# A change to a kernel

A Trainium2 kernel in raw Bass. Each change is traced through the code before it is run; then its result is given, and at the end why.

## The inputs

From the reference program:

~~~python
kernel_name = 'mk_flamingo_gated_d1_seqx_r8_b656b7'
~~~

The reference program's inputs, by name, type and shape:

~~~text
x: float32 [32, 100, 256]
ctx_2048: float32 [32, 1444, 256]
g_xattn: float32 [1]
g_ffn: float32 [1]
L0_xattn_Wq: float32 [256, 256]
L0_xattn_bq: float32 [256]
L0_xattn_Wk: float32 [256, 256]
L0_xattn_bk: float32 [256]
L0_xattn_Wv: float32 [256, 256]
L0_xattn_bv: float32 [256]
L0_xattn_Wo: float32 [256, 256]
L0_xattn_bo: float32 [256]
L0_ffn_Wr: float32 [256, 12]
L0_ffn_br: float32 [12]
L0_ffn_w1: float32 [12, 256, 640]
L0_ffn_b1: float32 [12, 640]
L0_ffn_w2: float32 [12, 640, 256]
L0_ffn_b2: float32 [12, 256]
L0_ffn_Wp1: float32 [256, 128]
L0_ffn_bp1: float32 [128]
L0_ffn_Wp2: float32 [128, 1]
L0_ffn_bp2: float32 [1]
~~~

## The kernel

This version passes the check below. Parts that the changes do not touch are left out, as marked.

~~~python
import concourse.bass as bass
from concourse import mybir
from contextlib import ExitStack
F32 = mybir.dt.float32
F32R = mybir.dt.float32r
I32 = mybir.dt.int32
U32 = mybir.dt.uint32
ALU = mybir.AluOpType
ACT = mybir.ActivationFunctionType
AX = mybir.AxisListType
B, SQ, D, T = 32, 100, 256, 1444
NH, HD = 16, 16
KD = D // 128
NT = (T + 127) // 128
# ... lines 15 to 22 left out
SCALE = 1.0 / float(HD) ** 0.5
EPS = 1e-5
NE, TOPK, FF = 12, 3, 640
FM = FF // 128
RT = 128
WX = KD * FF + FM
# ... lines 29 to 38 stand in the diff
WIDE = NT * (B - 1) + 13
SINGLE = NT * (B - 2) + 6
# ... lines 41 to 46 stand in the diff
    return divmod(g - offset, NT) if 0 <= g - offset < NT * B else (None, None)
# ... lines 48 to 54 stand in the diff
def wait(eng, sem, value):
    if not isinstance(value, int) or value > 0:
        eng.wait_ge(sem, value)
def program(nc, x, ctxT, g_xattn, g_ffn, wqT, bq, wkT, bk, wvT, bv, woT, bo, wr, br,
            w1, b1, w2, b2, wp1, bp1, wp2, bp2, out):
    xs = nc.dram_tensor("rows_by_expert", [NE * REGION, XW], F32, kind="Internal").ap()
    ys = nc.dram_tensor("results_by_token", [1 + SLOTS + TILES * RT, D], F32, kind="Internal").ap()
    x1s = nc.dram_tensor("after_attention", [B, SQ, D], F32, kind="Internal").ap()
    qd = nc.dram_tensor("queries", [2, 32, 2 * KD, 4, SQ], F32, kind="Internal").ap()
    with ExitStack() as ctx:
        table = ctx.enter_context(nc.sbuf_tensor("table", [128, 3 * TILES + NE], I32))
        wexp = ctx.enter_context(nc.sbuf_tensor("wexp", [128, NE + 1], F32))
        first = (nc.sbuf_base + 31) // 32 * 32
        w_all = nc.alloc_sbuf_tensor_at("w_all", [128, NE, WW], F32, offset=first)
# ... lines 69 to 75 stand in the diff
        def sb(name, shape, dt=F32):
            return ctx.enter_context(nc.sbuf_tensor(name, shape, dt))
        def pb(name, shape):
            return ctx.enter_context(nc.psum_tensor(name, shape, F32))
        def sem(name):
            return ctx.enter_context(nc.semaphore(name))
# ... lines 82 to 98 left out
        ident = sb("ident", [128, 128])
        tri = sb("tri", [SQ, SQ])
        ones = sb("ones", [SQ, SQ])
        lower = sb("lower", [SQ, NE, NE])
        kth = sb("kth", [SQ, TOPK, NE])
        base = sb("base", [SQ, NE])
        slots_i = sb("slots_i", [SQ, TOPK, NE], I32)
        slots = sb("slots", [SQ, TOPK, NE])
        slot_of = sb("slot_of", [SQ, TOPK, NE])
        counts = sb("counts", [SQ, 2 * NE])
        half = sb("half", [SQ, 1])
        eps = sb("eps", [SQ, 1])
        zero = sb("zero_col", [128, 1])
# ... lines 112 to 130 stand in the diff
        rstd1 = sb("rstd1", [SQ, 2])
        xT_q = sb("xT_q", [128, KD, SQ])
# ... lines 133 to 139 left out
        x_res = sb("x_res", [SQ, D])
        x1 = sb("x1", [SQ, D])
        heads = x1
        stats2 = sb("stats2", [SQ, 6])
# ... lines 144 to 150 stand in the diff
        small = sb("small", [SQ, 16])
        pexp = sb("pexp", [SQ, NE])
# ... lines 153 to 156 left out
        onehot = sb("onehot", [SQ, TOPK, NE])
        picked = sb("picked", [SQ, TOPK, NE])
        topv = sb("topv", [SQ, TOPK])
# ... lines 160 to 168 left out
        small_ps = pb("small_ps", [128, 512])
# ... lines 170 to 192 left out
        small_done = sem("small_done")
        small_read = sem("small_read")
# ... lines 195 to 222 left out
        counted = sem("counted")
        scattered = sem("scattered")
        dve_own = sem("dve_own")
# ... lines 226 to 233 stand in the diff
        experts_in = sem("experts_in")
        N_WEIGHTS, N_CONST, ROW = 9, 8 + NE + TOPK, 76
        k0 = [128 * TPC * j for j in range(NC)]
        def stack_keys(eng, b, j, o, some):
            for q in some:
                dst = k_stack[b % 2][:, 4 * o + q, k0[j]:k0[j] + CW[j]].bitcast(F32)
# ... lines 240 to 259 stand in the diff
            def load_ctx(c):
                b, j = divmod(c, NC)
                wait(sp, ctx_split, c)
                sp.dma_start(ctx_raw[:, :, 0:CW[j]], ctxT[b][:, :, k0[j]:k0[j] + CW[j]]).then_inc(ctx_in, 16)
            def load_experts(some):
                for e in some:
                    sp.dma_start(w_all[:, e, 0:KD * FF].rearrange("p (k f) -> p k f", k=KD), w1[e]).then_inc(experts_in, 16)
                    sp.dma_start(w_all[:, e, KD * FF:WX], b1[e]).then_inc(experts_in, 16)
                    sp.dma_start(w_all[:, e, WX:WW].rearrange("p (m d) -> p m d", m=FM), w2[e]).then_inc(experts_in, 16)
# ... lines 269 to 281 left out
            for g in range(FIRST, LAST):
                b = batch_at(g, AT_NEG)
                if b is not None:
                    wait(sp, small_read, SMALL_NO["nm", b] + 1)
# ... lines 286 to 303 left out
                if b is not None:
# ... lines 305 to 308 left out
                    for e in range(2):
                        rows, cols = slice(HD * e, HD * e + HD), slice(SQ * e, SQ * e + SQ)
# ... lines 311 to 319 left out
                if b is not None and b + 1 < B:
                    wait(sp, small_done, SMALL_NO["xq", b] + 1)
                    sp.dma_start(x_in[:], x[b + 1]).then_inc(x_loaded, 16)
                b = batch_at(g, AT_POST - 8)
                if b is not None:
                    if b > 0:
                        sp.wait_ge(small_read, SMALL_NO["o", b - 1] + 1)
                    sp.dma_start(x_res[:], x[b]).then_inc(res_loaded, 16)
                b = batch_at(g, AT_POST + 4)
                if b is not None:
                    wait(sp, small_read, SMALL_NO["o", b] + 1)
                    sp.dma_start(x1s[b], x1[:]).then_inc(x1_stored, 16)
                if g == NT * B:
                    sp.wait_ge(v_done, NT * B)
# ... lines 334 to 337 left out
                    load_experts(range(0, 3))
                if g == NT * (B - 1) + AT_PV + 1:
# ... lines 340 to 356 stand in the diff
            pool.memset(ident[:], 0.0).then_inc(pool_setup, 1)
            pool.wait_ge(pool_setup, 1)
            pool.affine_select(out=ident[:], in_=ident[:], compare_op=ALU.not_equal, fill=1.0, base=0,
                               pattern=[[-1, 128]], channel_multiplier=1).then_inc(const_ready, 1)
# ... lines 361 to 363 left out
            def constants():
                pool.memset(tri[:], 1.0).then_inc(pool_setup, 1)
                pool.memset(lower[:], 1.0).then_inc(pool_setup, 1)
                pool.memset(ones[:], 1.0).then_inc(const_ready, 1)
                pool.wait_ge(pool_setup, 3)
                pool.affine_select(out=tri[:], in_=tri[:], compare_op=ALU.is_gt, fill=0.0, base=0,
                                   pattern=[[1, SQ]], channel_multiplier=-1).then_inc(const_ready, 1)
                pool.affine_select(out=lower[:], in_=lower[:], compare_op=ALU.is_gt, fill=0.0, base=0,
                                   pattern=[[1, NE], [-1, NE]], channel_multiplier=0).then_inc(const_ready, 1)
                for e in range(NE):
                    pool.memset(base[:, e:e + 1], float(e * REGION)).then_inc(const_ready, 1)
                for k in range(TOPK):
                    pool.memset(kth[:, k, :], float(k)).then_inc(const_ready, 1)
                pool.iota(slots_i[:], pattern=[[0, TOPK], [0, NE]], base=1,
                          channel_multiplier=1).then_inc(const_ready, 1)
                pool.memset(counts[:], 0.0).then_inc(counted, 1)
                pool.wait_ge(counted, 1)
            def split(c):
# ... lines 382 to 385 left out
                for k, cols in parts:
                    ins = pool.tensor_tensor(ctx_hi[:, c % 2, k, cols], ctx_raw[:, k, cols],
# ... lines 388 to 390 left out
                for k, cols in parts:
                    ins = pool.tensor_tensor(ctx_lo[:, c % 2, k, cols], ctx_raw[:, k, cols],
# ... lines 393 to 395 left out
            def inv_std(mv, rstd, ready):
                pool.tensor_tensor(rstd[:, 1:2], mv[:, 1:2], eps[:], ALU.add).then_inc(pool_own, 1)
# ... lines 398 to 400 left out
            for g in range(FIRST, LAST):
# ... lines 402 to 406 left out
                    constants()
                if g == NT * B - 6:
# ... lines 409 to 416 stand in the diff
                    inv_std(mv1, rstd1, rstd1_ready)
                b = batch_at(g, AT_POST - 6)
                if b is not None:
                    wait(pool, res_loaded, 16 * (b + 1))
                    wait(pool, const_row_ready, 1)
                    pool.tensor_tensor(x_res[:], x_res[:], const_row[:], ALU.add).then_inc(xconst_ready, 1)
                b = batch_at(g, AT_POST + 3)
                if b is not None:
                    wait(pool, mv2_ready, b + 1)
                    inv_std(mv2, rstd2, rstd2_ready)
                b = batch_at(g, AT_POST + 12)
# ... lines 428 to 437 stand in the diff
        def _(act):
            act.wait_ge(weights_in, 16 * N_WEIGHTS)
            act.activation(gate[:], gate_raw[:], ACT.Tanh).then_inc(gate_ready, 1)
            def exps(g, u):
# ... lines 442 to 444 left out
                n, tw = UH * (NT * b + i) + u, TW[i]
# ... lines 446 to 451 left out
            for p in range(2):
                row = k_stack[p][96:97, :, :].rearrange("p j t -> p (j t)").bitcast(F32)
                for i in range(2):
                    act.dma_start(row[:, ROW * ROW * i:ROW * ROW * (i + 1)],
                                  ones[0:ROW, 0:ROW]).then_inc(ones_rows, 16)
            for g in range(FIRST, LAST):
                b = batch_at(g, AT_POST)
                if b is not None:
                    wait(act, pv_done, visit_of(NT * (b + 1) - 1) + 1)
# ... lines 461 to 463 left out
                if b is not None:
                    wait(act, small_done, SMALL_NO["xq", b] + 1)
                    act.activation(xT_q[:].rearrange("p k s -> p (k s)"), small_ps[:, 0:KD * SQ],
                                   ACT.Copy).then_inc(small_read, 1)
                b = batch_at(g, AT_POST + 2)
                if b is not None:
# ... lines 470 to 475 stand in the diff
                    act.activation(xnT[:].rearrange("p k s -> p (k s)"), small_ps[:, 0:KD * SQ],
                                   ACT.Copy).then_inc(small_read, 1)
                b = batch_at(g, AT_NEG)
                if b is not None:
                    wait(act, small_done, SMALL_NO["nm", b] + 1)
                    wait(act, max_row_in, 16 * b)
                    act.activation(neg_max_rows[:], small_ps[0:NH, 0:SQ], ACT.Copy).then_inc(small_read, 1)
                exps(g, 1)
                b = batch_at(g, AT_XQ + 2)
                if b is not None:
                    wait(act, small_done, SMALL_NO["qt", b] + 1)
# ... lines 487 to 502 left out
                if b is not None:
# ... lines 504 to 506 left out
                    if b >= 2:
                        act.wait_ge(pv_done, visit_of(NT * (b - 2) + i) + 1)
# ... lines 509 to 526 left out
                    act.activation(ew[:], topv[:], ACT.Exp, bias=small[:, 3:4],
                                   accum_out=small[:, 4:5]).then_inc(ew_ready, 1)
                if g == NT * B:
# ... lines 530 to 536 stand in the diff
            def link(ins):
                own[0] += 1
                ins.then_inc(setup, 1)
                dve.wait_ge(setup, own[0])
            dve.wait_ge(kv_in, 32)
            for i in (1, 0):
                link(dve.tensor_copy(w_hi[:, i], w_kv[:, i]))
                link(dve.tensor_tensor(w_lo[:, i], w_kv[:, i], w_hi[:, i].bitcast(F32), ALU.subtract))
            dve.sem_inc(split_w, 1)
            def set_stack(p):
                dve.memset(q_stack[p][:].bitcast(F32), 0.0).then_inc(stack_ready, 1)
            def set_ones(p):
# ... lines 549 to 551 left out
                dve.sem_inc(v_ones_set, 1)
# ... lines 553 to 561 left out
            def then_chain(ins):
                n_chain[0] += 1
                ins.then_inc(dve_own, 1)
# ... lines 565 to 568 left out
            for g in range(FIRST, LAST):
# ... lines 570 to 572 left out
                if g == CONST_SLOT - 1:
                    dve.wait_ge(weights_in, 16 * N_WEIGHTS)
                    link(dve.tensor_copy(bv_wide[:, 0, :], bv_c[:, 0:1].broadcast_to([128, SQ])))
                    dve.tensor_copy(bv_wide[:, 1, :], bv_c[:, 1:2].broadcast_to([128, SQ])).then_inc(bias_ready, 1)
                if g == CONST_SLOT + 2:
                    set_stack(1)
                    set_ones(1)
                if g == CONST_SLOT + 4:
                    set_stack(2)
                    dve.memset(pv_ps[:], 0.0).then_inc(pv_zero, 1)
                    link(dve.memset(x_row[:], 0.0))
                    link(dve.memset(small[:], 0.0))
                maxes(g, 0)
                b = batch_at(g, AT_POST + 1)
# ... lines 587 to 592 stand in the diff
                    dve.tensor_tensor(heads[:].rearrange("p (h d) -> p h d", h=NH), u[:, :, 0:HD],
                                      inv_sum[:].unsqueeze(2).broadcast_to([SQ, NH, HD]),
                                      ALU.mult).then_inc(small_read, 1)
                b = batch_at(g, AT_POST + 3)
                if b is not None:
                    wait(dve, small_done, SMALL_NO["o", b] + 1)
                    wait(dve, xconst_ready, b + 1)
                    dve.scalar_tensor_tensor(x1[:], small_ps[0:SQ, 0:D], gate[0:SQ], x_res[:],
                                             ALU.mult, ALU.add).then_inc(small_read, 1)
                b = batch_at(g, AT_POST + 6)
                if b is not None:
                    wait(dve, small_done, SMALL_NO["lg", b] + 1)
                    dve.tensor_tensor(logits[:], small_ps[0:SQ, 0:NE], br_b[:], ALU.add).then_inc(small_read, 1)
# ... lines 606 to 614 left out
                if b is not None:
                    after_chain()
                    wait(dve, counted, b + 1)
# ... lines 618 to 622 left out
                if b is not None:
                    wait(dve, ew_ready, b + 1)
                    then_chain(dve.reciprocal(small[:, 5:6], small[:, 4:5]))
                    wait(dve, small_done, SMALL_NO["px", b] + 1)
                    dve.tensor_tensor(place[:], small_ps[0:SQ, 0:NE], base[:], ALU.add).then_inc(small_read, 1)
                b = batch_at(g, AT_POST + 11)
                if b is not None:
                    after_chain()
                    dve.tensor_reduce(chosen[:, NE:2 * NE], picked[:].rearrange("p k e -> p e k"),
                                      AX.X, ALU.add).then_inc(dve_own, 1)
# ... lines 633 to 635 left out
                if b is not None:
                    wait(dve, q_hi_ready, KD * (b + 1))
                    for o in range(KD):
                        ins = dve.scalar_tensor_tensor(
                            q_hl[:, 1, o, :], small_ps[:, o * SQ:o * SQ + SQ], bq_c[:, o:o + 1],
                            q_hl[:, 0, o, :].bitcast(F32), ALU.add, ALU.subtract)
                    ins.then_inc(small_read, 1)
                b = batch_at(g, AT_POST + 3)
                if b is not None:
                    wait(dve, small_read, SMALL_NO["o", b] + 1)
                    then_chain(dve.bn_stats(stats2[:], x1[:]))
                b = batch_at(g, AT_POST + 4)
# ... lines 648 to 655 stand in the diff
                    wait(dve, small_read, SMALL_NO["lg", b] + 1)
                    dve.tensor_reduce(small[:, 0:1], logits[:], AX.X, ALU.max,
                                      negate=True).then_inc(logits_ready, 1)
                b = batch_at(g, AT_POST + 7)
                if b is not None:
                    after_chain()
                    then_chain(dve.tensor_scalar(pr[:], pexp[:], small[:, 2:3], None, ALU.mult))
# ... lines 663 to 667 left out
                if b is not None:
# ... lines 669 to 671 left out
                    dve.tensor_scalar(small[:, 3:4], topv[:, 0:1], -1.0, None,
                                      ALU.mult).then_inc(topv_ready, 1)
# ... lines 674 to 726 left out
                if g == CONST_SLOT + 1:
# ... lines 728 to 731 left out
                    dve.sem_inc(small_read, 1)
                    dve.tensor_scalar(const_row[:], const_row[:], gate[0:SQ], None,
                                      ALU.mult).then_inc(const_row_ready, 1)
# ... lines 735 to 745 left out
                if b is not None:
                    wait(dve, rstd1_ready, b + 1)
                    wait(dve, mv1_ready, b + 1)
                    dve.tensor_scalar(x_in[:], x_in[:], mv1[:, 0:1], rstd1[:, 0:1], ALU.subtract,
                                      ALU.mult).then_inc(xln_ready, 1)
                b = batch_at(g, AT_POST + 8)
                if b is not None:
                    after_chain()
                    then_chain(dve.tensor_tensor(onehot[:], rank[:].unsqueeze(1).broadcast_to([SQ, TOPK, NE]),
                                                 kth[:], ALU.is_equal))
# ... lines 756 to 805 stand in the diff
                b, i = tile_at(g, AT_SCORE)
                if b is None:
                    return
                n = UH * (NT * b + i) + u
# ... lines 810 to 813 left out
                if n == UH * (WIDE - AT_SCORE):
                    pe.wait_ge(v_read, NT * B)
# ... lines 816 to 885 left out
            def small_job(kind, b):
                wait(pe, small_read, SMALL_NO[kind, b])
                bank = small_ps
# ... lines 889 to 910 left out
                if kind == "ut":
                    wait(pe, pv_read, b + 1)
                    for u in range(4):
                        ins = pe.transpose(bank[0:SQ, 128 * u:128 * u + 128], pv_out[:, u * SQ:u * SQ + SQ],
                                           ident[:])
                if kind == "at":
                    for k in range(KD):
                        ins = pe.transpose(bank[:, k * SQ:k * SQ + SQ], heads[:, 128 * k:128 * k + 128],
                                           ident[0:SQ, 0:SQ])
                if kind == "o":
                    for k in range(KD):
                        ins = pe.matmul(bank[0:SQ, 0:D], headsT[:, k, :], w_qo[:, 1, k, :],
                                        start=(k == 0), stop=(k == KD - 1))
# ... lines 924 to 930 stand in the diff
                        ins = pe.matmul(bank[0:SQ, 0:NE], xnT[:, k, :], wr_sb[:, k, :],
                                        start=(k == 0), stop=(k == KD - 1))
                if kind == "px":
                    wait(pe, chosen_ready, b + 1)
                    wait(pe, counted, b + 1)
                    if b == 0:
# ... lines 937 to 942 stand in the diff
                maxes(g, 0)
                values(g, 0)
                for kind, b in small_jobs(g):
                    if kind == "nm":
                        small_job(kind, b)
# ... lines 948 to 956 left out
                for kind, b in small_jobs(g):
                    if kind != "nm":
                        small_job(kind, b)
            pe.wait_ge(small_read, len(SMALL_NO))
# ... lines 961 to 967 stand in the diff
        def pb(name, shape):
            return ctx.enter_context(nc.psum_tensor(name, shape, F32))
        def sem(name):
            return ctx.enter_context(nc.semaphore(name))
        AHEAD, OUT, SLOTBUFS = 5, 4, 6
        PARTS, TPP = 5, B * SQ // 128
        STORES = [1, 2, 4, 6, 6, 6]
        sb("room_of_weights", [128, ROOM // 4 + (NE + 1) * D])
        ident = sb("ident2", [128, 128])
# ... lines 977 to 986 left out
        x1 = sb("x1_all", [128, TPP, D])
# ... lines 988 to 1004 left out
        xT_ps = pb("xT_ps", [128, KD * RT])
        h_ps = [pb(f"h_ps{c}", [128, 512]) for c in range(FM)]
        y_ps = [pb(f"y_ps{p}", [128, 512]) for p in range(2)]
# ... lines 1008 to 1013 stand in the diff
        xT_ready = sem("xT_ready")
        h_done = sem("h_done")
# ... lines 1016 to 1054 left out
        def _(pool):
            pool.memset(ident[:], 0.0).then_inc(own, 1)
            pool.memset(phi[:], 0.0).then_inc(always, 1)
            pool.iota(spare_i[:], pattern=[[128, TILES]], base=1 + SLOTS,
                      channel_multiplier=1).then_inc(consts, 1)
            pool.wait_ge(own, 1)
            pool.affine_select(out=ident[:], in_=ident[:], compare_op=ALU.not_equal, fill=1.0, base=0,
                               pattern=[[-1, 128]], channel_multiplier=1).then_inc(consts, 1)
# ... lines 1063 to 1065 left out
            pool.affine_select(out=of_batch[:], in_=of_batch[:], compare_op=ALU.is_ge, fill=0.0, base=0,
                               pattern=[[-4, B]], channel_multiplier=1).then_inc(own_pool, 1)
            pool.wait_ge(own_pool, 3)
            pool.affine_select(out=of_batch[:], in_=of_batch[:], compare_op=ALU.is_ge, fill=0.0, base=3,
                               pattern=[[4, B]], channel_multiplier=-1).then_inc(masks, 1)
            pool.wait_ge(masks, 1)
            pool.affine_select(out=to_rows[:], in_=to_rows[:], compare_op=ALU.is_ge, fill=0.0, base=0,
                               pattern=[[1, 128]], channel_multiplier=-4).then_inc(own_pool, 1)
            pool.wait_ge(own_pool, 4)
            pool.affine_select(out=to_rows[:], in_=to_rows[:], compare_op=ALU.is_ge, fill=0.0, base=3,
                               pattern=[[-1, 128]], channel_multiplier=4).then_inc(masks, 1)
            for t in range(TILES):
                stored_by(pool, t - 1)
                pool.wait_ge(y_read, t + 1)
                pool.indirect_dma_start(
                    out=ys, out_offset=bass.IndirectOffsetOnAxis(ap=slot[t % SLOTBUFS][:], axis=0),
                    in_=y_t[t % OUT][:], in_offset=None,
                    compute_op=ALU.add).then_inc(y_stored[t % OUT], 16)
            for p in range(OUT):
                pool.wait_ge(y_stored[p], 16 * len(range(p, TILES, OUT)))
        @block.sync
        def _(sp):
            def load_rows(t):
                row = sp.value_load(table[0:1, bass.ds(t + TILES, 1)], min_val=0, max_val=NE * REGION - RT)
                wait(sp, xT_done, t - AHEAD + 1)
                wait(sp, slot_ready, t - AHEAD + 1)
                sp.wait_ge(always, 1)
# ... lines 1093 to 1098 stand in the diff
                if t == NE:
                    sp.dma_start(wp1_sb[:], wp1).then_inc(loaded, 16)
                    sp.dma_start(bp1_c[:], bp1).then_inc(loaded, 16)
                    sp.dma_start(wp2_c[:], wp2).then_inc(loaded, 16)
                    sp.dma_start(bp2_c[:], bp2.partition_broadcast(B)).then_inc(loaded, 16)
                    sp.dma_start(gate_raw[:], g_ffn.partition_broadcast(128)).then_inc(loaded, 16)
                    sp.dma_start(x1[:], x1s.rearrange("b (q i) d -> (b q) i d", i=TPP)).then_inc(x1_in, 16)
            sp.wait_ge(w1_ready, TILES)
            sp.wait_ge(w2_ready, TILES)
            for p in range(OUT):
                sp.wait_ge(y_stored[p], 16 * len(range(p, TILES, OUT)))
            for i in range(PARTS):
                sp.dma_start(res[:, pieces[i], :], results[:, pieces[i], :]).then_inc(res_in[i], 16)
            for i in range(len(outs)):
                sp.wait_ge(final, i + 1)
                sp.dma_start(out.rearrange("b (q i) d -> (b q) i d", i=TPP)[:, outs[i], :],
                             x1[:, outs[i], :]).then_inc(stored, 16)
            sp.wait_ge(stored, 16 * len(outs))
        @block.scalar
# ... lines 1118 to 1123 stand in the diff
            def x_copy(t):
                act.wait_ge(xT_done, t + 1)
                wait(act, h_done, FM * t)
# ... lines 1127 to 1130 left out
            for t in range(TILES):
                for c in range(FM):
                    act.wait_ge(h_done, FM * t + c + 1)
# ... lines 1134 to 1136 left out
                    act.activation(hid[t % 2][:, c, :], h_ps[c][:, 0:RT], ACT.Relu,
                                   bias=w1_c[t % 2][:, KD * FF + c:KD * FF + c + 1]).then_inc(h_relu, 1)
                if on(t + 1):
                    x_copy(t + 1)
                if on(t + 2):
                    act.wait_ge(h_relu, FM * (t + 1))
# ... lines 1143 to 1155 left out
        def _(dve):
# ... lines 1157 to 1162 left out
            def places(t):
                column[t] = dve.value_load(table[0:1, bass.ds(t + 2 * TILES, 1)], min_val=0, max_val=NE)
                dve.wait_ge(x_in[t % AHEAD], 16 * (t // AHEAD + 1))
                wait(dve, slot_ready, t)
                of_rows = x_t[t % AHEAD][:, bass.ds(column[t] + D, 1)]
                dve.scalar_tensor_tensor(no_slot[:], of_rows, 0.0, spare[:, t:t + 1],
                                         ALU.is_equal, ALU.mult).then_inc(no_slot_ready, 1)
                dve.wait_ge(no_slot_ready, t + 1)
                stored_by(dve, t - SLOTBUFS)
# ... lines 1172 to 1177 stand in the diff
            dve.wait_ge(own, 1)
            dve.wait_ge(consts, 2)
            link(dve.tensor_copy(spare[:], spare_i[:]))
            link(dve.memset(b2_w[:, NE, :], 0.0))
            places(0)
            copy_w2(0)
            link(dve.tensor_tensor(b2_w[:, 0:NE, :], b2_w[:, 0:NE, :],
                                   wexp[:, 0:NE].unsqueeze(2).broadcast_to([128, NE, D]), ALU.mult))
            for t in range(TILES + 1):
                if on(t + 1):
                    places(t + 1)
                if on(t - 1):
# ... lines 1190 to 1192 left out
                    dve.scalar_tensor_tensor(
                        y_t[(t - 1) % OUT][:], y_ps[(t - 1) % 2][:, 0:D], wexp[:, bass.ds(column[t - 1], 1)],
                        b2_w[:, bass.ds(column[t - 1], 1), :].rearrange("p o d -> p (o d)"),
                        ALU.mult, ALU.add).then_inc(y_read, 1)
# ... lines 1197 to 1303 left out
~~~

## The check

Each version is built for the chip and then run in the instruction-level simulator with its race detector on. The run must end, and the outputs must be finite and agree with the reference within bounds. A version can fail by a data race, a semaphore race, a deadlock, NaN or inf, wrong values, a read of memory that it has not written, or a refusal by the build. The simulator fills memory that was never written with NaN and refuses most reads of bytes that still belong to an earlier tile.

## Change 1, to the kernel above

~~~diff
--- before.py
+++ after.py
@@ -29,10 +29,10 @@
 WW = WX + FM * D
 ROOM = (4 * NE * WW + 31) // 32 * 32
 TILES = (B * SQ * TOPK + NE * (RT - 1)) // RT
-REGION = B * SQ + RT
+REGION = B * SQ + 2 * RT
 XW = D + NE + 1
 SLOTS = B * SQ
-NCMP = (B * SQ + RT - 1) // RT
+FIRST_EXPERTS = 10
 AT_XQ, AT_MAX, AT_NEG, AT_SCORE, AT_PV, AT_POST = -5, 6, 18, 20, 21, 33
 FIRST, LAST = AT_XQ - 5, NT * (B - 1) + AT_POST + 13
 PROBS = 10
@@ -41,6 +41,7 @@
 SMALL = {AT_XQ: "xq", AT_XQ + 1: "qt", AT_NEG: "nm", AT_POST: "ut", AT_POST + 1: "at", AT_POST + 2: "o",
          AT_POST + 4: "xt", AT_POST + 5: "lg", AT_POST + 9: "px"}
 CONST_SLOT = 3
+PAD_SLOT = NT * (B - 1) + AT_PV + 11
 def batch_at(g, offset):
     return (g - offset) // NT if (g - offset) % NT == 0 and 0 <= g - offset < NT * B else None
 def tile_at(g, offset):
@@ -48,7 +49,7 @@
 def small_jobs(g):
     jobs = [(kind, batch_at(g, at)) for at, kind in SMALL.items() if batch_at(g, at) is not None]
     jobs.sort(key=lambda job: job[0] != "nm")
-    return jobs + [("const", 0)] * (g == CONST_SLOT)
+    return jobs + [("const", 0)] * (g == CONST_SLOT) + [("pads", 0)] * (g == PAD_SLOT)
 def visit_of(tile):
     return tile // 2 if tile < SINGLE else SINGLE // 2 + tile - SINGLE
 SMALL_NO = {job: n for n, job in enumerate(job for g in range(FIRST, LAST) for job in small_jobs(g))}
@@ -69,7 +70,7 @@
         b2_w = nc.alloc_sbuf_tensor_at("b2_w", [128, NE + 1, D], F32, offset=first + ROOM)
         attention(nc, x, ctxT, g_xattn, wqT, bq, wkT, bk, wvT, bv, woT, bo, wr, br,
                   xs, ys, x1s, qd, table, wexp, w_all, b2_w, w1, b1, w2, b2)
-        experts(nc, xs, ys, x1s, table, wexp, w_all, b2_w, g_ffn, wp1, bp1, wp2, bp2, out)
+        experts(nc, xs, ys, x1s, table, wexp, w_all, b2_w, g_ffn, w1, b1, w2, wp1, bp1, wp2, bp2, out)
 def attention(nc, x, ctxT, g_xattn, wqT, bq, wkT, bk, wvT, bv, woT, bo, wr, br,
               xs, ys, x1s, qd, table, wexp, w_all, b2_w, w1, b1, w2, b2):
     with ExitStack() as ctx:
@@ -112,19 +113,19 @@
         ctx_raw = sb("ctx_raw", [128, KD, 128 * TPC])
         tail = ctx_raw[:].rearrange("p k c -> p (k c)")
         zero_rows, ones_wide = tail[:, 0:XW], tail[0:SQ, 272:400]
-        tile_no_i, tile_no = tail[:, 400:400 + TILES].bitcast(I32), tail[:, 500:500 + TILES]
-        full_i, full = tail[:, 600:600 + NCMP].bitcast(I32), tail[:, 640:640 + NCMP]
+        tile_no_i, tile_no = tail[:, 400:401].bitcast(I32), tail[:, 401:402]
+        last_rows = [tail[0:SQ, 404 + XW * i:404 + XW * (i + 1)] for i in range(2)]
         q_stack[1] = sb("q_stack1", [97, NP, 2 * SQ], F32R)
         v_ones.append(sb("v_ones1", [128, NT, NH, VW]))
         w_kv = v_ones[1][:].rearrange("p t h v -> p (t h v)")[:, 0:2 * KD * D].rearrange(
             "p (i k o) -> p i k o", i=2, k=KD)
         probs = sb("probs", [128, PROBS, UH * SQ])
         room = probs[:].rearrange("p n q -> p (n q)")
-        totals, tmp, pad, ntiles, ends = (room[:, 32 * i:32 * i + n] for i, n in enumerate((2 * NE, NE, NE, NE, NE)))
-        t_exp, t_before, t_valid, t_row = (room[:, 192 + 96 * i:192 + 96 * i + TILES] for i in range(4))
-        more = room[:, 640:640 + NE * NCMP].rearrange("p (e c) -> p e c", e=NE)
-        past = room[:, 1024:1024 + TILES * NE].rearrange("p (t e) -> p t e", t=TILES)
-        skipped = room[:, 2560:2560 + TILES * NE].rearrange("p (t e) -> p t e", t=TILES)
+        totals, tmp, share, ntiles, ends = (room[:, 32 * i:32 * i + n] for i, n in enumerate((2 * NE, NE, NE, NE, NE)))
+        past = room[:, 160:160 + 2 * NE].rearrange("p (i e) -> p i e", i=2)
+        t_past = room[:, 192:194]
+        t_valid, t_offset = room[:, 194:195], room[:, 195:196]
+        t_cols = room[:, 196:199]
         x_in = sb("x_in", [SQ, D])
         stats1 = sb("stats1", [SQ, 6])
         mv1 = sb("mv1", [SQ, 2])
@@ -144,7 +145,6 @@
         mv2 = sb("mv2", [SQ, 2])
         rstd2 = sb("rstd2", [SQ, 2])
         x_row = sb("x_row", [SQ, XW])
-        xn = x_row[:, 0:D]
         xnT = sb("xnT", [128, KD, SQ])
         headsT = xnT
         logits = sb("logits", [SQ, NE])
@@ -226,8 +226,8 @@
         tail_consts = sem("tail_consts")
         tail_own = sem("tail_own")
         totals_done = sem("totals_done")
-        pad_ready = sem("pad_ready")
         table_ready = sem("table_ready")
+        table_done = sem("table_done")
         cleared = sem("cleared")
         res_cleared = sem("res_cleared")
         pool_own = sem("pool_own")
@@ -240,20 +240,23 @@
                 src = k_hl[32 * q:32 * q + 32, o, :, 0:CW[j]].bitcast(F32)
                 eng.dma_start(dst[0:64, :], src).then_inc(k_stacked[j][o], 16)
                 eng.dma_start(dst[64:96, :], src[:, 1, :]).then_inc(k_stacked[j][o], 16)
-        N_TAIL = 4
+        N_TAIL = 5
         results = ys[1:1 + SLOTS, :].rearrange("(p i) d -> p i d", p=128)
         def clear_pads(eng, some):
-            eng.wait_ge(pad_ready, 1)
+            eng.wait_ge(small_read, SMALL_NO["pads", 0] + 1)
+            eng.wait_ge(tail_consts, N_TAIL)
             for e in some:
                 row = eng.value_load(table[0:1, 3 * TILES + e:3 * TILES + e + 1], min_val=0,
-                                     max_val=NE * REGION - RT)
-                eng.dma_start(xs[bass.ds(row, RT), :].rearrange("(r p) d -> p r d", p=128),
-                              zero_rows.unsqueeze(1).broadcast_to([128, RT // 128, XW])).then_inc(cleared, 16)
+                                     max_val=NE * REGION - 2 * RT)
+                eng.dma_start(xs[bass.ds(row, 2 * RT), :].rearrange("(r p) d -> p r d", p=128),
+                              zero_rows.unsqueeze(1).broadcast_to([128, 2, XW])).then_inc(cleared, 16)
         drain_banks = [score_ps[0], score_ps[1], v_ps, k_ps]
         def banks_of(n):
             return 2 if n < UH * (WIDE - AT_SCORE) + 4 else 4
         def score_bank(n):
             return score_ps[n % 2] if n < UH * (WIDE - AT_SCORE) else drain_banks[n % 4]
+        def row_buf(b):
+            return x_row[:] if b < B - 2 else last_rows[b - (B - 2)]
         block = ctx.enter_context(nc.Block())
         @block.sync
         def _(sp):
@@ -340,17 +343,16 @@
                     sp.wait_ge(score_done, UH * NT * (B - 1))
                     sp.wait_ge(max_done, NH * NC * (B - 1))
                     sp.wait_ge(pv_done, visit_of(NT * (B - 1) - 1) + 1)
-                    load_experts(range(3, 10))
+                    load_experts(range(3, FIRST_EXPERTS))
                 if g == NT * B + AT_PV - 1:
                     sp.wait_ge(score_done, UH * NT * B)
                     sp.wait_ge(max_done, NH * NC * B)
-                    load_experts(range(10, NE))
                     sp.dma_start(b2_w[:, 0:NE, :], b2.partition_broadcast(128)).then_inc(experts_in, 16)
-            clear_pads(sp, range(0, NE, 2))
+                if g == PAD_SLOT:
+                    clear_pads(sp, range(0, 9))
             sp.wait_ge(x1_stored, 16 * B)
-            sp.wait_ge(cleared, 16 * NE)
             sp.wait_ge(res_cleared, 16)
-            sp.wait_ge(experts_in, 16 * (3 * NE + 1))
+            sp.wait_ge(experts_in, 16 * (3 * FIRST_EXPERTS + 1))
         @block.gpsimd
         def _(pool):
             pool.memset(zero[:], 0.0).then_inc(const_ready, 1)
@@ -409,8 +411,9 @@
                     pool.wait_ge(ctx_split, NC * B)
                     pool.memset(zero_rows, 0.0).then_inc(tail_consts, 1)
                     pool.memset(ones_wide, 1.0).then_inc(tail_consts, 1)
-                    pool.iota(tile_no_i, pattern=[[1, TILES]], base=0, channel_multiplier=0).then_inc(tail_consts, 1)
-                    pool.iota(full_i, pattern=[[RT, NCMP]], base=0, channel_multiplier=0).then_inc(tail_consts, 1)
+                    pool.iota(tile_no_i, pattern=[[1, 1]], base=0, channel_multiplier=1).then_inc(tail_consts, 1)
+                    for rows in last_rows:
+                        pool.memset(rows[:, XW - 1:XW], 0.0).then_inc(tail_consts, 1)
                 b = batch_at(g, AT_XQ - 2)
                 if b is not None:
                     wait(pool, mv1_ready, b + 1)
@@ -428,10 +431,12 @@
                 if b is not None:
                     wait(pool, row_ready, b + 1)
                     pool.tensor_tensor(counts[:], counts[:], chosen[:], ALU.add).then_inc(counted, 1)
+                    if b == B - 1:
+                        pool.wait_ge(cleared, 16 * NE)
                     for k in range(TOPK):
                         pool.indirect_dma_start(
                             out=xs, out_offset=bass.IndirectOffsetOnAxis(ap=row_of[:, k:k + 1], axis=0),
-                            in_=x_row[:], in_offset=None).then_inc(scattered, 16)
+                            in_=row_buf(b), in_offset=None).then_inc(scattered, 16)
             pool.wait_ge(counted, B + 1)
             pool.wait_ge(scattered, 16 * TOPK * B)
         @block.scalar
@@ -470,6 +475,8 @@
                     wait(act, small_done, SMALL_NO["at", b] + 1)
                     act.activation(headsT[:].rearrange("p k s -> p (k s)"), small_ps[:, 0:KD * SQ],
                                    ACT.Copy).then_inc(small_read, 1)
+                    if b == B - 1:
+                        clear_pads(act, range(9, NE))
                 b = batch_at(g, AT_POST + 5)
                 if b is not None:
                     wait(act, small_done, SMALL_NO["xt", b] + 1)
@@ -530,7 +537,6 @@
                     act.wait_ge(tail_consts, N_TAIL)
                     act.dma_start(results, zero_rows[:, 0:D].unsqueeze(1).broadcast_to(
                         [128, SLOTS // 128, D])).then_inc(res_cleared, 16)
-            clear_pads(act, range(1, NE, 2))
         @block.vector
         def _(dve):
             own = [0]
@@ -587,6 +593,11 @@
                 if b is not None:
                     wait(dve, small_done, SMALL_NO["ut", b] + 1)
                     wait(dve, x1_stored, 16 * b)
+                    if b == B - 1:
+                        dve.wait_ge(small_done, SMALL_NO["pads", 0] + 1)
+                        dve.tensor_tensor(table[0:1, 3 * TILES:], small_ps[0:1, 0:NE], base[0:1, :],
+                                          ALU.add).then_inc(small_read, 1)
+                        dve.wait_ge(small_done, SMALL_NO["ut", b] + 1)
                     u = small_ps[0:SQ, :].rearrange("p (h c) -> p h c", h=NH)
                     then_chain(dve.reciprocal(inv_sum[:].unsqueeze(2), u[:, :, HD:VW]))
                     after_chain()
@@ -648,8 +659,11 @@
                 if b is not None:
                     wait(dve, rstd2_ready, b + 1)
                     wait(dve, mv2_ready, b + 1)
-                    wait(dve, scattered, 16 * TOPK * b)
-                    dve.tensor_scalar(xn, x1[:], mv2[:, 0:1], rstd2[:, 0:1], ALU.subtract,
+                    if b < B - 2:
+                        wait(dve, scattered, 16 * TOPK * b)
+                    else:
+                        dve.wait_ge(tail_consts, N_TAIL)
+                    dve.tensor_scalar(row_buf(b)[:, 0:D], x1[:], mv2[:, 0:1], rstd2[:, 0:1], ALU.subtract,
                                       ALU.mult).then_inc(xn_ready, 1)
                 b = batch_at(g, AT_POST + 6)
                 if b is not None:
@@ -756,50 +770,43 @@
                 b = batch_at(g, AT_POST + 9)
                 if b is not None:
                     after_chain()
-                    then_chain(dve.tensor_reduce(x_row[:, D:D + NE], slot_of[:].rearrange("p k e -> p e k"),
+                    then_chain(dve.tensor_reduce(row_buf(b)[:, D:D + NE], slot_of[:].rearrange("p k e -> p e k"),
                                                  AX.X, ALU.add))
                     then_chain(dve.tensor_scalar(slots[:], slots[:], float(SQ), None, ALU.add))
                 b = batch_at(g, AT_POST + 11)
                 if b is not None:
                     after_chain()
+                    wait(dve, scattered, 16 * TOPK * b)
                     dve.tensor_copy(row_of[:], route[:]).then_inc(row_ready, 1)
             n_tail = [0]
-            def step(ins):
-                n_tail[0] += 1
+            def step(ins, n=1):
+                n_tail[0] += n
                 ins.then_inc(tail_own, 1)
                 dve.wait_ge(tail_own, n_tail[0])
-            def wide(ap, shape, axis):
-                return ap.unsqueeze(axis).broadcast_to(shape)
             dve.wait_ge(tail_consts, N_TAIL)
             dve.wait_ge(pv_done, visit_of(NT * B - 1) + 1)
             step(dve.tensor_copy(tile_no, tile_no_i))
-            step(dve.tensor_copy(full, full_i))
             dve.wait_ge(totals_done, 1)
             step(dve.tensor_copy(totals, small_ps[:, 0:2 * NE]))
-            step(dve.tensor_tensor(pad[0:SQ, :], base[:], totals[0:SQ, 0:NE], ALU.add))
-            dve.tensor_copy(table[0:SQ, 3 * TILES:], pad[0:SQ, :]).then_inc(pad_ready, 1)
-            step(dve.tensor_tensor(more, wide(totals[:, 0:NE], [128, NE, NCMP], 2),
-                                   wide(full, [128, NE, NCMP], 1), ALU.is_gt))
-            step(dve.tensor_reduce(ntiles, more, AX.X, ALU.add))
-            step(dve.tensor_scalar(ntiles, ntiles, 1.0, None, ALU.max))
+            step(dve.tensor_scalar(tmp, totals[:, 0:NE], 1.0, None, ALU.max))
+            step(dve.tensor_scalar(share, tmp, 1.0 / RT, (RT - 1) / (2.0 * RT), ALU.mult, ALU.add))
+            step(dve.tensor_scalar(ntiles, share, 8388608.0, -8388608.0, ALU.add, ALU.add))
             step(dve.tensor_tensor_scan(ends, ntiles, zero_rows[:, 0:NE], 0.0, ALU.add, ALU.add))
-            step(dve.tensor_tensor(past, wide(ends, [128, TILES, NE], 1), wide(tile_no, [128, TILES, NE], 2), ALU.is_le))
-            step(dve.tensor_tensor(skipped, past, wide(ntiles, [128, TILES, NE], 1), ALU.mult))
-            step(dve.tensor_reduce(t_exp, past, AX.X, ALU.add))
-            step(dve.tensor_reduce(t_before, skipped, AX.X, ALU.add))
-            step(dve.tensor_scalar(t_valid, t_exp, float(NE) - 0.5, float(RT), ALU.is_lt, ALU.mult))
-            step(dve.tensor_copy(table[:, 2 * TILES:3 * TILES], t_exp))
-            step(dve.tensor_scalar(t_exp, t_exp, float(NE - 1), None, ALU.min))
-            step(dve.tensor_tensor(t_row, tile_no, t_before, ALU.subtract))
-            step(dve.tensor_tensor(t_row, t_row, t_valid, ALU.mult))
-            step(dve.scalar_tensor_tensor(t_row, t_exp, float(REGION), t_row, ALU.mult, ALU.add))
-            step(dve.tensor_copy(table[:, 0:TILES], t_exp))
-            step(dve.tensor_copy(table[:, TILES:2 * TILES], t_row))
-            step(dve.tensor_scalar(tmp, totals[:, 0:NE], 1.0, None, ALU.max))
+            dve.tensor_scalar(past[:, 0, :], ends, tile_no, None, ALU.is_le).then_inc(tail_own, 1)
+            step(dve.scalar_tensor_tensor(past[:, 1, :], ends, tile_no, ntiles, ALU.is_le, ALU.mult), 2)
+            step(dve.tensor_reduce(t_past, past, AX.X, ALU.add))
+            dve.tensor_copy(t_cols[:, 2:3], t_past[:, 0:1]).then_inc(tail_own, 1)
+            dve.tensor_scalar(t_cols[:, 0:1], t_past[:, 0:1], float(NE - 1), None, ALU.min).then_inc(tail_own, 1)
+            step(dve.tensor_scalar(t_valid, t_past[:, 0:1], float(NE) - 0.5, float(RT), ALU.is_lt, ALU.mult), 3)
+            step(dve.scalar_tensor_tensor(t_offset, t_past[:, 1:2], tile_no, t_valid, ALU.subtract, ALU.mult))
+            dve.scalar_tensor_tensor(t_cols[:, 1:2], t_cols[:, 0:1], float(REGION), t_offset,
+                                     ALU.mult, ALU.subtract).then_inc(table_ready, 1)
             step(dve.reciprocal(tmp, tmp))
             step(dve.memset(wexp[:, NE:NE + 1], 0.0))
             step(dve.tensor_tensor(wexp[:, 0:NE], totals[:, NE:2 * NE], tmp, ALU.mult))
-            dve.sem_inc(table_ready, 1)
+            dve.wait_ge(table_done, 1)
+            step(dve.tensor_copy(table[0:1, 0:3 * TILES].rearrange("p (i t) -> p i t", i=3),
+                                 small_ps[0:1, 0:3 * 128].rearrange("p (i t) -> p i t", i=3)[:, :, 0:TILES]))
         @block.tensor
         def _(pe):
             def scores(g, u):
@@ -924,7 +931,7 @@
                 if kind == "xt":
                     wait(pe, xn_ready, b + 1)
                     for k in range(KD):
-                        ins = pe.transpose(bank[:, k * SQ:k * SQ + SQ], xn[:, 128 * k:128 * k + 128],
+                        ins = pe.transpose(bank[:, k * SQ:k * SQ + SQ], row_buf(b)[:, 128 * k:128 * k + 128],
                                            ident[0:SQ, 0:SQ])
                 if kind == "lg":
                     for k in range(KD):
@@ -937,6 +944,9 @@
                         pe.wait_ge(const_ready, N_CONST)
                     pe.matmul(bank[0:SQ, 0:NE], tri[:], chosen[:, 0:NE], start=True, stop=False)
                     ins = pe.matmul(bank[0:SQ, 0:NE], ones[:], counts[:, 0:NE], start=False, stop=True)
+                if kind == "pads":
+                    pe.wait_ge(counted, B)
+                    ins = pe.matmul(bank[0:SQ, 0:NE], ones[:], counts[:, 0:NE], start=True, stop=True)
                 ins.then_inc(small_done, 1)
             for g in range(FIRST, LAST):
                 scores(g, 0)
@@ -961,7 +971,12 @@
             pe.wait_ge(counted, B + 1)
             pe.wait_ge(tail_consts, N_TAIL)
             pe.matmul(small_ps[:, 0:2 * NE], ones_wide, counts[:], start=True, stop=True).then_inc(totals_done, 1)
-def experts(nc, xs, ys, x1s, table, wexp, w_all, b2_w, g_ffn, wp1, bp1, wp2, bp2, out):
+            pe.wait_ge(table_ready, 1)
+            pe.wait_ge(tail_own, 10)
+            for i in range(3):
+                ins = pe.matmul(small_ps[0:1, 128 * i:128 * i + 128], t_cols[:, i:i + 1], ident[:], start=True, stop=True)
+            ins.then_inc(table_done, 1)
+def experts(nc, xs, ys, x1s, table, wexp, w_all, b2_w, g_ffn, w1, b1, w2, wp1, bp1, wp2, bp2, out):
     with ExitStack() as ctx:
         def sb(name, shape, dt=F32):
             return ctx.enter_context(nc.sbuf_tensor(name, shape, dt))
@@ -1008,6 +1023,7 @@
         consts = sem("consts")
         own = sem("own2")
         x_in = [sem(f"x_in{p}") for p in range(AHEAD)]
+        late_in = {e: sem(f"late_in{e}") for e in range(FIRST_EXPERTS, NE)}
         w1_ready = sem("w1_ready")
         w2_ready = sem("w2_ready")
         xT_done = sem("xT_done")
@@ -1093,6 +1109,10 @@
                 sp.dma_start(x_t[t % AHEAD][:], xs[bass.ds(row, RT), :]).then_inc(x_in[t % AHEAD], 16)
             for t in range(AHEAD - 1):
                 load_rows(t)
+            for e in range(FIRST_EXPERTS, NE):
+                sp.dma_start(w_all[:, e, 0:KD * FF].rearrange("p (k f) -> p k f", k=KD), w1[e]).then_inc(late_in[e], 16)
+                sp.dma_start(w_all[:, e, KD * FF:WX], b1[e]).then_inc(late_in[e], 16)
+                sp.dma_start(w_all[:, e, WX:WW].rearrange("p (m d) -> p m d", m=FM), w2[e]).then_inc(late_in[e], 16)
             for t in range(TILES):
                 if on(t + AHEAD - 1):
                     load_rows(t + AHEAD - 1)
@@ -1118,6 +1138,8 @@
         def _(act):
             def copy_w1(t):
                 expert = act.value_load(table[0:1, bass.ds(t, 1)], min_val=0, max_val=NE - 1)
+                if FIRST_EXPERTS <= t < NE:
+                    act.wait_ge(late_in[t], 16 * 3)
                 wait(act, h_done, FM * (t - 1))
                 act.activation(w1_c[t % 2][:], w_all[:, bass.ds(expert, 1), 0:WX].rearrange("p o w -> p (o w)"),
                                ACT.Copy).then_inc(w1_ready, 1)
@@ -1172,6 +1194,8 @@
                 dve.tensor_tensor(slot[t % SLOTBUFS][:], no_slot[:], of_rows, ALU.add).then_inc(slot_ready, 1)
             def copy_w2(t):
                 expert = dve.value_load(table[0:1, bass.ds(t, 1)], min_val=0, max_val=NE - 1)
+                if FIRST_EXPERTS <= t < NE:
+                    dve.wait_ge(late_in[t], 16 * 3)
                 wait(dve, y_done, t - 1)
                 dve.tensor_copy(w2_c[t % 2][:].rearrange("p m d -> p (m d)"),
                                 w_all[:, bass.ds(expert, 1), WX:WW].rearrange("p o w -> p (o w)")).then_inc(w2_ready, 1)
~~~

### Trace

1. Hunks in diff order.
- Constants: REGION 3328 to 3456, NCMP gone, FIRST_EXPERTS = 10, PAD_SLOT added.
- small_jobs: a "pads" job at PAD_SLOT, so SMALL_NO gains one entry.
- Signatures: experts takes w1, b1, w2.
- Tail views: tile_no is one column, two last_rows of XW = 269 columns in ctx_raw. probs views are smaller (past, t_past, t_valid, t_offset, t_cols).
- xn is removed and row_buf(b) added. pad_ready is removed and table_done added.
- clear_pads: waits on small_read and tail_consts (N_TAIL = 5), clears 256 rows.
- SP: experts 3 to 9 loaded here, clear_pads for e 0..8 at PAD_SLOT.
- Pool: iota by partition, memsets of last_rows, wait on cleared before the last scatters.
- ACT: clear_pads for e 9..11 after "at" of b = 31.
- DVE: pads read inside the "ut" block of b = 31, normalised rows to row_buf, scattered wait moved, tail arithmetic shortened.
- PE: "xt" reads row_buf, the "pads" matmul, three table matmuls at the end.
- Experts: late_in semaphores, late loads, waits in copy_w1 and copy_w2.

2. Constants by hand. NT = 12, B = 32. TILES = (9600 + 12*127)//128 = 11124//128 = 86. PAD_SLOT = 12*31 + 21 + 11 = 404. For b = 31 the jobs fall at ut 405, at 406, o 407, xt 409, lg 410, px 414. FIRST = -10 and LAST = 372 + 33 + 13 = 418, so all of them lie in the loop.

3. Is anything else queued at g = 404? A job needs (404 - offset) % 12 == 0, so offset % 12 == 8. The SMALL offsets mod 12 are 7, 8, 6, 9, 10, 11, 1, 2, 6. Only AT_XQ + 1 = -4 matches, giving 408, which is not below NT*B = 384. So "pads" is alone in its slot. Call its number P. Slot 405 holds only "ut" for b = 31, hence SMALL_NO["ut", 31] = P + 1.

4. Can the pads matmul itself start? It runs `pe.wait_ge(counted, B)`, value 32. counted gets 1 from the memset and one per batch, so 32 means b = 30 was added. Pool adds it at g = 360 + 45 = 405, after row_ready = 31, which DVE gives at g = 404. DVE's new wait there is `scattered, 16 * TOPK * 30`, the scatters of batches 0..29, issued by Pool at g = 393 for b = 29. None of those lines needs a PE result after P. small_job also waits small_read >= P, met by the reads of earlier jobs. The matmul runs and small_done reaches P + 1.

5. Who reads pads? Only the new lines in DVE's block for AT_POST + 1, reached at g = 406 for b = 31. The printed order there is:
`wait(dve, small_done, SMALL_NO["ut", b] + 1)`, value P + 2;
`wait(dve, x1_stored, 16 * b)`;
`if b == B - 1:` `dve.wait_ge(small_done, SMALL_NO["pads", 0] + 1)`, value P + 1;
the tensor_tensor into table with `.then_inc(small_read, 1)`;
again `dve.wait_ge(small_done, SMALL_NO["ut", b] + 1)`.
The first wait is an unchanged context line and has no condition on b.

6. Can PE deliver P + 2 before that read? small_job("ut", 31) opens with `wait(pe, small_read, SMALL_NO[kind, b])`, value P + 1. small_read must therefore count the pads read. small_done is P + 1 until the ut transposes finish. DVE wants P + 2 before it issues the pads read; PE wants that read before it issues the transposes.

7. Could small_read reach P + 1 otherwise? The scheme gives one increment per job, as `pe.wait_ge(small_read, len(SMALL_NO))` and the `small_read, SMALL_NO[...] + 1` waits show. Jobs after P have not been done, so their readers have nothing to count. ACT's "at" copy waits small_done of "at", which is later still. SP and ACT only wait in clear_pads. The helper `wait` skips only values of 0 or less. Nothing breaks the cycle, and no interleaving avoids it: DVE is one in-order stream and so is PE.

8. The other streams at that point. SP at g = 404 waits small_read >= P + 1 in clear_pads and stops. ACT stops at "at" of b = 31. Pool stops at its next wait for the last batch. All follow the same cycle.

9. Remaining places, briefly. Clearing: the pads row is base[e] plus the counts of batches 0..30; the last batch adds at most 100 rows and the tile padding 127, so 256 rows cover both, and Pool holds the last scatters for `cleared >= 16 * NE`. The largest start is 11*3456 + 3100 = 41116, under 41472 - 256 = 41216. Sound.

10. Tile count rounding: share = n/128 + 127/256. n = 1 gives 0.504, to 1; n = 128 gives 1.496, to 1; n = 129 gives 1.504, to 2. Adding 2^23 rounds to an integer, so the ceiling is right.

11. tail_own: 1 tile_no, 2 totals, 3 tmp, 4 share, 5 ntiles, 6 ends, 8 past, 9 t_past, 12 after the three column operations, 13 t_offset. table_ready follows DVE's wait for 13, so PE's wait for 10 adds nothing unsafe. t_cols[:, 0:1] and the rest are fp32, M = 1 and N = 128 lie within one PSUM bank, and PSUM is read by VectorE, as the Trainium skill's PSUM page permits.

12. last_rows end at column 404 + 538 = 942 of a view with 256*TPC columns. TPC is defined in omitted lines, so whether 942 fits is left open. late_in: three DMAs of 16 match the waits for 48, and experts 10 and 11 are waited for at t = 10 and 11. Since every expert has at least one tile, expert 11 cannot appear before t = 11, nor expert 10 before t = 10.

13. Weighing. Everything after the last batch's attention is moot if DVE and PE stop. The cycle in steps 5 to 7 is certain on every schedule. The arithmetic, clearing and late weight loads hold up where printed. The forecast is a deadlock near g = 405, with DVE waiting for "ut" and PE waiting for the read of "pads".

Verdict before the run: it deadlocks (chance of passing: 3 in 100).

### Result

The version deadlocked.

~~~text
DeadlockException: Deadlock detected!
simulate(): machine quiescent with 9 timeline(s) still parked — deadlock:
  Core 0: PE waits for ACT, ACT waits for PE.
  Core 0: PE is stuck at I-37525 (EventSemaphore, just before kernel.py:921): small_read (Sem128) is 283 and must be >= 284. ACT I-11700 (Activation, kernel.py:476) would add 1, but ACT is stuck at it; 6 more instructions would add to it.
  Core 0: ACT is stuck at I-11700 (Activation, kernel.py:476): small_done (Sem127) is 284 and must be >= 286. PE I-37529 (Matmult, kernel.py:921) would add 1, but comes 4 instructions after I-37525, where PE is stuck; 5 more instructions would add to it.
  Core 0: SP is stuck at I-2804 (EventSemaphore, just before kernel.py:249): small_read (Sem128) is 283 and must be >= 284. ACT I-11700 (Activation, kernel.py:476) would add 1, but ACT is stuck at it; 6 more instructions would add to it.
  Core 0: PL is stuck at I-4721 (TensorTensor, kernel.py:399): mv2_ready (Sem148) is 31 and must be >= 32. DVE I-17725 (BNStatsAggregate, kernel.py:702) would add 1, but comes 7 instructions after I-17713, where DVE is stuck.
  Core 0: DVE is stuck at I-17713 (EventSemaphore, just before kernel.py:598): small_done (Sem127) is 284 and must be >= 285. PE I-37529 (Matmult, kernel.py:921) would add 1, but comes 4 instructions after I-37525, where 
~~~

## Trying a fix

Steps 5 to 7 found this. P is 283: DVE at I-17713 waits for small_done 285, the "ut" job, ahead of the pads read, while PE at I-37525 waits for small_read 284, which only that read supplies. The message is cut inside its DVE line.

~~~diff
--- before.py
+++ after.py
@@ -592,5 +592,4 @@
                 b = batch_at(g, AT_POST + 1)
                 if b is not None:
-                    wait(dve, small_done, SMALL_NO["ut", b] + 1)
                     wait(dve, x1_stored, 16 * b)
                     if b == B - 1:
@@ -598,5 +597,5 @@
                         dve.tensor_tensor(table[0:1, 3 * TILES:], small_ps[0:1, 0:NE], base[0:1, :],
                                           ALU.add).then_inc(small_read, 1)
-                        dve.wait_ge(small_done, SMALL_NO["ut", b] + 1)
+                    wait(dve, small_done, SMALL_NO["ut", b] + 1)
                     u = small_ps[0:SQ, :].rearrange("p (h c) -> p h c", h=NH)
                     then_chain(dve.reciprocal(inv_sum[:].unsqueeze(2), u[:, :, HD:VW]))
~~~

DVE now waits only for 284 before reading pads; that read raises small_read to 284, PE issues "ut", and DVE waits for 285 before reading it, as it does for every batch. The x1_stored wait needs only the store of batch 30, at g = 397, before SP stops at 404. No count changes. The risk is a second fault in the clearing, the table tail or the late loads, none of which has run yet. Chance of passing: 85 in 100.

The patched version passed the check.

The run confirms that the patched order lets DVE and PE pass the last batch, and that no later fault shows in the check; it was not run on a chip. The patch cures the fault with no added wait and gives up no part of the change. The wait for `x1_stored`, left ahead of the pads read, is not needed by that read and could follow it. The two hunks were tested together only.

## Why change 1 failed

The rule comes from the code: the reader of each job in the shared bank must increment `small_read` before PE starts the next job, so it must not first wait for that next job. Before the change there was no pads job, and each reader waited only for its own. A chip would hang too (not run): the waits are in the program and no timing satisfies them.

The trace in hindsight. The forecast was right, with the right cause. Step 1 is loose where it says that the `scattered` wait moved: it stays before the row write for `b < B - 2`, is dropped there for the last two batches, and a further one is added before `row_of` for every batch. Steps 5 to 7 decided it, and step 8's stalls of SP, ACT and Pool match the message. Step 12 left open whether `last_rows`, ending at column 942, fit, since TPC stands in left-out lines; the patched version keeps that layout, so the check accepts it. Steps 9 to 11 on clearing, rounding and the `tail_own` count concern code that the patched version keeps unchanged; its pass agrees with them in the simulator and settles nothing about the chip.

To carry over. When a job is inserted into a chain that shares one PSUM bank under a done and a read counter, check that its reader waits and increments on its engine before that engine waits for any later job of the chain, and that nothing else the reader waits for depends on a later job.
